# A change to a kernel

A Trainium2 kernel in Tile for eight cores. Each change is traced through the code before it is run; then its result is given, and at the end why.

## The inputs

From the reference program:

~~~python
kernel_name = 'mk_sandwich_d2_jaxref_r4_734202'
~~~

The reference program's inputs, by name, type and shape, before any split over the cores:

~~~text
L0_attn_x: bfloat16 [4, 1024, 256]
L0_attn_Wq: bfloat16 [256, 256]
L0_attn_Wk: bfloat16 [256, 256]
L0_attn_Wv: bfloat16 [256, 256]
L0_ffn_theta: bfloat16 [256, 256]
L0_ffn_phi: bfloat16 [256, 256]
L0_ffn_theta_noise: bfloat16 [256, 256]
L0_ffn_phi_noise: bfloat16 [256, 256]
L1_attn_w_qkv: bfloat16 [3, 16, 16, 256]
L1_attn_w_o: bfloat16 [256, 256]
L1_ffn_w1_w: bfloat16 [1024, 256]
L1_ffn_w1_s: bfloat16 [1024]
L1_ffn_w2_w: bfloat16 [1024, 256]
L1_ffn_w2_s: bfloat16 [1024]
L1_ffn_h1_w: bfloat16 [1024, 1024]
L1_ffn_h1_s: bfloat16 [1024]
L1_ffn_h2_w: bfloat16 [1024, 1024]
L1_ffn_h2_s: bfloat16 [1024]
L1_ffn_w3_w: bfloat16 [256, 1024]
L1_ffn_w3_s: bfloat16 [256]
~~~

## The kernel

This version passes the check below.

~~~python
import math
from contextlib import ExitStack
import ml_dtypes
import numpy as np
import concourse.bass as bass
import concourse.tile as tile
from concourse import mybir
BF = mybir.dt.bfloat16
F32 = mybir.dt.float32
ACT = mybir.ActivationFunctionType
ALU = mybir.AluOpType
AX = mybir.AxisListType
GROUPS = [list(range(8))]
LAG = 3
EPS = 1e-5
ALL8 = ("core_a", "core_b", "hbm")
def input_shard_spec():
    return {
        "L0_attn_x": (("core_a", "core_b"), None, None),
        "L1_ffn_w1_w": (ALL8, None),
        "L1_ffn_w2_w": (ALL8, None),
        "L1_ffn_h1_w": (ALL8, None),
        "L1_ffn_h2_w": (ALL8, None),
        "L1_ffn_w3_w": (None, ALL8),
        "L1_ffn_w1_s": (ALL8,),
        "L1_ffn_w2_s": (ALL8,),
        "L1_ffn_h1_s": (ALL8,),
        "L1_ffn_h2_s": (ALL8,),
    }
def const_table():
    t = np.zeros((2, 128, 192), np.float32)
    i = np.arange(128)
    q = np.arange(64)
    for j in range(2):
        ok = (i[None, :] <= i[:, None]) if j == 1 else (i[None, :] < i[:, None])
        t[j, :, 0:128] = np.where(ok, 0.0, -1e30)
        t[j, 0:64, 128:192] = q[:, None] <= q[None, :]
        t[j, 64:128, 128:192] = (q[:, None] <= q[None, :]) if j == 1 else (q[:, None] < q[None, :])
    return t.astype(ml_dtypes.bfloat16)
def static_table():
    t = np.zeros((128, 264), np.float32)
    i = np.arange(128)
    t[:, 0:128] = np.eye(128)
    t[:, 128:256] = np.where(i[None, :] <= i[:, None], 0.0, -1e30)
    t[:, 256:264] = i[:, None] // 16 == np.arange(8)[None, :]
    return t.astype(ml_dtypes.bfloat16)
def kernel(tc, ins, outs):
    nc = tc.nc
    out = outs[0]
    V, S, P, G, D = nc.vector, nc.scalar, nc.tensor, nc.gpsimd, nc.sync
    with (
        tc.sbuf_pool(name="cst", bufs=1) as cst,
        tc.sbuf_pool(name="wk", bufs=2) as wk,
        tc.psum_pool(name="ps", bufs=1) as ps,
    ):
        def psA(shape, dt=F32, name="pa"):
            return ps.tile(shape, dt, name=name, tag="pa", bufs=3)
        def psS(shape, dt=F32, name="pS"):
            return ps.tile(shape, dt, name=name, tag="pS", bufs=2)
        def copy(eng, out, in_):
            (eng.copy if eng is S else eng.tensor_copy)(out=out, in_=in_)
        jd = D.partition_id() % 2
        pid_v = V.partition_id()
        jv = pid_v % 2
        jp = P.partition_id() % 2
        jg = G.partition_id() % 2
        ctab = nc.inline_tensor(const_table(), name="ctab")
        stab = nc.inline_tensor(static_table(), name="stab")
        xb = cst.tile([128, 4, 2, 256], BF, name="xb", tag="g0")
        x_src = ins["L0_attn_x"][0].rearrange("(w p two) d -> p w two d", p=128, two=2)
        CS = cst.tile([128, 264], BF, name="CS")
        for w in range(2):
            D.dma_start(out=xb[:, 2 * w:2 * w + 2], in_=x_src[:, 2 * w:2 * w + 2])
            if w == 0:
                D.dma_start(out=CS[:], in_=stab[:])
        ang = [cst.tile([128, 2, 512], BF, name=f"ang{n}") for n in range(2)]
        D.dma_start(out=ang[1][:, 0], in_=ins["L0_ffn_phi"].rearrange("(b p) d -> p b d", p=128))
        D.dma_start(out=ang[1][:, 1], in_=ins["L0_ffn_phi_noise"].rearrange("(b p) d -> p b d", p=128))
        C = cst.tile([128, 192], BF, name="C")
        D.dma_start(out=C[:], in_=ctab[bass.ds(jd, 1)].rearrange("o p c -> (o p) c"))
        ident = CS[:, 0:128]
        mbias = [CS[:, 128:256], C[:, 0:128]]
        hmask = CS[:, 256:264]
        mask01 = C[:, 128:192]
        def load(nm, src, shape, eng, dt=BF):
            t = cst.tile(shape, dt, name=nm)
            eng.dma_start(out=t[:], in_=src)
            return t
        e0 = cst.tile([128, 4096], BF, name="e0", tag="hs1")
        e1 = cst.tile([128, 4096], BF, name="e1", tag="hs0")
        wqk_n = e1[:, 0:1024].rearrange("p (n b d) -> p n b d", n=2, b=2)
        S.dma_start(out=wqk_n[:, 0], in_=ins["L0_attn_Wq"].rearrange("(b p) d -> p b d", p=128))
        S.dma_start(out=wqk_n[:, 1], in_=ins["L0_attn_Wk"].rearrange("(b p) d -> p b d", p=128))
        S.dma_start(out=ang[0][:, 0], in_=ins["L0_ffn_theta"].rearrange("(b p) d -> p b d", p=128))
        S.dma_start(out=ang[0][:, 1], in_=ins["L0_ffn_theta_noise"].rearrange("(b p) d -> p b d", p=128))
        wv_n = load("wv_n", ins["L0_attn_Wv"].rearrange("(b p) d -> p b d", p=128), [128, 2, 256], S)
        wqkv_n = e1[:, 2048:3584].rearrange("p (b m) -> p b m", b=6)
        D.dma_start(out=wqkv_n, in_=ins["L1_attn_w_qkv"].rearrange("q h k m -> (q h k) m").rearrange("(b p) m -> p b m", p=128))
        wo_n = load("wo_n", ins["L1_attn_w_o"].rearrange("(b p) d -> p b d", p=128), [128, 2, 256], D)
        w12_n = cst.tile([128, 2, 256], BF, name="w12_n")
        D.dma_start(out=w12_n[:, 0], in_=ins["L1_ffn_w1_w"][:])
        D.dma_start(out=w12_n[:, 1], in_=ins["L1_ffn_w2_w"][:])
        h_n = cst.tile([128, 2, 1024], BF, name="h_n", tag="g1")
        D.dma_start(out=h_n[:, 0], in_=ins["L1_ffn_h1_w"][:])
        D.dma_start(out=h_n[:, 1], in_=ins["L1_ffn_h2_w"][:])
        sc_b = cst.tile([128, 6], BF, name="sc_b")
        D.dma_start(out=sc_b[:, 4:6], in_=ins["L1_ffn_w3_s"].rearrange("(b p) -> p b", p=128))
        w3_n = load("w3_n", ins["L1_ffn_w3_w"].rearrange("(b p) i -> p b i", p=128), [128, 2, 128], D)
        for n, k in enumerate(["w1_s", "w2_s", "h1_s", "h2_s"]):
            D.dma_start(out=sc_b[:, n:n + 1], in_=ins["L1_ffn_" + k].rearrange("(p b) -> p b", b=1))
        epsb = cst.tile([128, 1], F32, name="epsb")
        V.memset(epsb[:], EPS)
        floor = cst.tile([128, 1], F32, name="floor")
        V.memset(floor[:], 2.0 ** -60)
        csT = cst.tile([128, 2, 512], BF, name="csT")
        MAGIC = 12582912.0
        bia = cst.tile([128, 2], F32, name="bia")
        G.memset(bia[:, 0:1], 0.25)
        G.memset(bia[:, 1:2], MAGIC)
        S.preload_act_table_set("silu_and_others")
        def mean_var(src, mv):
            st = wk.tile([128, 6], F32, name="st", tag="st", bufs=8)
            V.bn_stats(out=st[:], in_=src)
            V.bn_aggr(out=mv, in_=st[:])
        def rstd_of(var, n, eps=True):
            r = wk.tile([128, n], F32, name="rstd", tag="rstd", bufs=8)
            S.activation(out=r[:], in_=var, func=ACT.Ln, bias=epsb[:] if eps else 0.0)
            S.activation(out=r[:], in_=r[:], func=ACT.Exp, scale=-0.5)
            return r
        def rstd_newton(var, n, eps=True, between=lambda n: None):
            v, y, t = (wk.tile([128, n], F32, name="nw" + c, tag="nw" + c, bufs=4) for c in "vyt")
            if eps:
                V.tensor_scalar(out=v[:], in0=var, scalar1=EPS, scalar2=None, op0=ALU.add)
                var = v[:]
            between(0)
            V.tensor_scalar(out=t[:].bitcast(mybir.dt.int32), in0=var.bitcast(mybir.dt.int32), scalar1=1, scalar2=None, op0=ALU.arith_shift_right)
            between(1)
            V.tensor_scalar(out=y[:].bitcast(mybir.dt.int32), in0=t[:].bitcast(mybir.dt.int32), scalar1=-1, scalar2=0x5F3759DF, op0=ALU.mult, op1=ALU.add)
            for i in range(2):
                between(2 + 3 * i)
                V.scalar_tensor_tensor(out=t[:], in0=y[:], scalar=-0.5, in1=y[:], op0=ALU.mult, op1=ALU.mult)
                between(3 + 3 * i)
                V.tensor_tensor(out=t[:], in0=t[:], in1=var, op=ALU.mult)
                between(4 + 3 * i)
                V.scalar_tensor_tensor(out=y[:], in0=t[:], scalar=1.5, in1=y[:], op0=ALU.add, op1=ALU.mult)
            return y
        def transpose_group(blocks, dst, eng):
            pt = psA([128, len(blocks), 128], BF, name="wtp")
            for i, b in enumerate(blocks):
                P.transpose(out=pt[:, i], in_=b, identity=ident)
            copy(eng, dst, pt[:])
        wqkT = e1[:, 1024:2048].rearrange("p (n b d) -> p n b d", n=2, b=2)
        A = cst.tile([128, 2, 256], BF, name="A")
        xn = e0[:, 0:2048].rearrange("p (w s d) -> p w s d", s=2, w=4)
        xnT = e0[:, 2048:4096].rearrange("p (k s q) -> p k s q", k=2, s=2)
        GT = cst.tile([128, 2, 512], BF, name="GT")
        xo = cst.tile([128, 4, 256], BF, name="xo")
        mv0 = [cst.tile([128, 4, 2], F32, name=f"mv0{h}") for h in range(2)]
        ta, tu = ([wk.tile([128, 512], F32, name=f"ang_{c}", tag="f2k", bufs=4) for _ in range(2)] for c in "au")
        def stat(hf, i):
            mean_var(xb[:, 2 * hf + i // 2, i % 2], mv0[hf][:, i])
        def norm(hf, r0):
            for i in range(4):
                V.tensor_scalar(out=xn[:, 2 * hf + i // 2, i % 2], in0=xb[:, 2 * hf + i // 2, i % 2],
                                scalar1=mv0[hf][:, i, 0:1], scalar2=r0[:, i:i + 1], op0=ALU.subtract, op1=ALU.mult)
        def xpose(hf):
            for s in range(2):
                transpose_group([xn[:, 2 * hf + w, s, 128 * k:128 * (k + 1)] for k in range(2) for w in range(2)],
                                xnT[:, :, s, 256 * hf:256 * hf + 256].rearrange("p k (w q) -> p k w q", w=2), S)
        def turns(n):
            S.activation(out=ta[n][:], in_=ta[n][:], func=ACT.Identity, scale=1.0 / (2 * math.pi), bias=bia[:, 0:1] if n == 0 else 0.0)
            S.activation(out=tu[n][:], in_=ta[n][:], func=ACT.Identity, bias=bia[:, 1:2])
        def gram(hf):
            for jb in range(2):
                pG = psA([128, 256], name="pG")
                for ib in range(2):
                    P.matmul(out=pG[:], lhsT=A[:, ib, 128 * jb:128 * (jb + 1)],
                             rhs=xnT[:, ib, bass.ds(jp, 1), 256 * hf:256 * (hf + 1)].rearrange("p o q -> p (o q)"), start=ib == 0, stop=ib == 1)
                copy(S if jb else V, GT[:, jb, 256 * hf:256 * (hf + 1)], pG[:])
        ET = mybir.EngineType
        with tc.manual_schedule(engines={ET.Activation, ET.Pool, ET.DVE, ET.PE}):
            for n in range(2):
                transpose_group([wqk_n[:, n, ib, 128 * db:128 * (db + 1)] for db in range(2) for ib in range(2)],
                                wqkT[:, n].rearrange("p a (b q) -> p (a b) q", b=2), S)
            for n in range(2):
                G.tensor_tensor(out=ta[n][:], in0=ang[n][:, 0], in1=ang[n][:, 1], op=ALU.add)
            G.tensor_copy(out=xo[:], in_=xb[:, :, bass.ds(jg, 1)].rearrange("p w o d -> p w (o d)"))
            for i in range(4):
                stat(0, i)
            r0 = rstd_newton(mv0[0][:, :, 1], 4, between=lambda n: stat(1, n // 2) if n % 2 == 0 and n < 8 else None)
            for ib in range(2):
                pA = psA([128, 256])
                for db in range(2):
                    P.matmul(out=pA[:], lhsT=wqkT[:, 0, db, 128 * ib:128 * (ib + 1)], rhs=wqkT[:, 1, db], start=db == 0, stop=db == 1)
                S.mul(out=A[:, ib], in_=pA[:], mul=1.0 / 16)
            turns(0)
            norm(0, r0)
            xpose(0)
            r1 = rstd_newton(mv0[1][:, :, 1], 4)
            norm(1, r1)
            turns(1)
            xpose(1)
            for n in range(2):
                V.scalar_tensor_tensor(out=ta[n][:], in0=tu[n][:], scalar=-MAGIC, in1=ta[n][:], op0=ALU.add, op1=ALU.subtract)
            S.activation(out=tu[0][:], in_=ta[0][:], func=ACT.Sin, scale=-6.283185)
            sin1 = S.activation(out=csT[:, :, 256:512], in_=ta[1][:].rearrange("p (b o) -> p b o", b=2), func=ACT.Sin, scale=-6.283185)
            G.tensor_scalar(out=csT[:, :, 0:256], in0=tu[0][:].rearrange("p (b o) -> p b o", b=2), scalar1=-1.0, scalar2=None, op0=ALU.add)
            S.preload_act_table_set("natural_log_exp_and_others")
            gram(0)
            gram(1)
            last_of = {e: [i for i in nc.cur_bb.bb.instructions if i.engine == e][-1] for e in (ET.Activation, ET.Pool, ET.DVE, ET.PE)}
        def centre(dst, src, eng, nm):
            for b in range(2):
                mv = cst.tile([128, 2], F32, name=f"cm_{nm}{b}")
                mean_var(src[b], mv[:])
                eng.tensor_scalar(out=dst[b], in0=src[b], scalar1=mv[:, 0:1], scalar2=None, op0=ALU.subtract)
        def post_ln(src, res, dst, var_extra=None, rstd=rstd_of, evac=False):
            mv = wk.tile([128, 2], F32, name="mv", tag="mv", bufs=8)
            mean_var(src, mv[:])
            if evac:
                e = wk.tile([128, 256], F32, name="evac", tag="z", bufs=3)
                S.copy(out=e[:], in_=src)
                src = e[:]
            if var_extra is not None:
                V.tensor_tensor(out=mv[:, 1:2], in0=mv[:, 1:2], in1=var_extra, op=ALU.add)
            r = rstd(mv[:, 1:2], 1, eps=var_extra is None)
            V.scalar_tensor_tensor(out=dst, in0=src, scalar=r[:], in1=res, op0=ALU.mult, op1=ALU.add)
        def pre_norm_T(x, dst, eng, rstd=rstd_of):
            mv = wk.tile([128, 2], F32, name="mvp", tag="mv", bufs=8)
            mean_var(x, mv[:])
            r = rstd(mv[:, 1:2], 1)
            xnb = wk.tile([128, 256], BF, name="xnb", tag="xnb", bufs=3)
            V.tensor_scalar(out=xnb[:], in0=x, scalar1=mv[:, 0:1], scalar2=r[:], op0=ALU.subtract, op1=ALU.mult)
            transpose_group([xnb[:, 128 * k:128 * (k + 1)] for k in range(2)], dst, eng)
        x2 = [cst.tile([128, 256], F32, name=f"x2_{t}") for t in range(4)]
        x2kv = [cst.tile([128, 2, 2, 2, 64], BF, name=f"x2kv{t}") for t in range(4)]
        xs = [cst.tile([128, 2, 128], BF, name=f"xs{t}") for t in range(4)]
        xall = [cst.tile([128, 8, 256], BF, name=f"xall{t}") for t in range(4)]
        def layer0(t):
            nk = 128 * (t + 1)
            sp = psS([128, 2, 512])
            for s in range(2):
                for k in range(2):
                    P.matmul(out=sp[:, s, 0:nk], lhsT=GT[:, k, 128 * t:128 * (t + 1)], rhs=xnT[:, k, s, 0:nk], start=k == 0, stop=k == 1)
                    if k == 0:
                        P.matmul(out=sp[:, s, nk - 128:nk], lhsT=ident, rhs=mbias[s], start=False, stop=False, skip_group_check=True)
            nm = wk.tile([128, 1], F32, name="nm", bufs=4)
            V.tensor_reduce(out=nm[:], in_=sp[:, :, 0:nk], axis=AX.XY, op=ALU.max, negate=True)
            yield
            pr = wk.tile([128, 2, 512], BF, name="pr")
            sm = wk.tile([128, 1], F32, name="sm", bufs=4)
            with tc.issue_after(sin1.ins):
                S.activation(out=pr[:, :, 0:nk], in_=sp[:, :, 0:nk], func=ACT.Exp, bias=nm[:], accum_out=sm[:])
            yield
            prT = wk.tile([128, 2, 4, 128], BF, name="prT")
            pt = psA([128, 2, 4, 128], BF, name="prt")
            for s in range(2):
                for w in range(t + 1):
                    P.transpose(out=pt[:, s, w], in_=pr[:, s, 128 * w:128 * (w + 1)], identity=ident)
            for s in range(2):
                copy(V if s else S, prT[:, s, 0:t + 1], pt[:, s, 0:t + 1])
            yield
            U = wk.tile([128, 2, 128], BF, name="U")
            pu = psA([128, 2, 128], name="pu")
            for db in range(2):
                for s in range(2):
                    for w in range(t + 1):
                        P.matmul(out=pu[:, db], lhsT=xn[:, w, s, 128 * db:128 * (db + 1)], rhs=prT[:, s, w],
                                 start=(s == 0 and w == 0), stop=(s == 1 and w == t))
            copy(S, U[:], pu[:])
            yield
            py = ps.tile([128, 256], F32, name="py", tag="pa", bufs=3)
            for db in range(2):
                P.matmul(out=py[:], lhsT=U[:, db], rhs=wv[:, db], start=db == 0, stop=db == 1)
            se = wk.tile([128, 1], F32, name="se", bufs=4)
            V.tensor_scalar(out=se[:], in0=sm[:], scalar1=sm[:], scalar2=EPS, op0=ALU.mult, op1=ALU.mult)
            x1 = wk.tile([128, 256], F32, name="x1", bufs=4)
            post_ln(py[:], xo[:, t], x1[:], var_extra=se[:], evac=True)
            yield
            x1T = wk.tile([128, 2, 128], BF, name="x1T", bufs=2)
            pre_norm_T(x1[:], x1T[:], S)
            yield
            pf = psS([128, 512], name="pf")
            for k in range(2):
                P.matmul(out=pf[:], lhsT=x1T[:, k], rhs=csT[:, k], start=k == 0, stop=k == 1)
            sq = wk.tile([128, 512], F32, name="sq", tag="f2k", bufs=4)
            S.activation(out=sq[:], in_=pf[:], func=ACT.Square)
            z = wk.tile([128, 256], F32, name="z", tag="z", bufs=3)
            G.tensor_tensor(out=z[:], in0=sq[:, 0:256], in1=sq[:, 256:512], op=ALU.add)
            S.activation(out=z[:], in_=z[:], func=ACT.Ln, bias=floor[:])
            S.activation(out=z[:], in_=z[:], func=ACT.Exp, scale=0.5)
            yield
            mv = wk.tile([128, 2], F32, name="mvz", tag="mv", bufs=8)
            mean_var(z[:], mv[:])
            r = rstd_of(mv[:, 1:2], 1)
            x2s = wk.tile([128, 256], F32, name="x2s", bufs=3)
            V.scalar_tensor_tensor(out=x2s[:], in0=z[:], scalar=r[:], in1=x1[:], op0=ALU.mult, op1=ALU.add)
            sh = wk.tile([128, 1], F32, name="sh", bufs=4)
            G.tensor_tensor(out=sh[:], in0=mv[:, 0:1], in1=r[:], op=ALU.mult)
            G.tensor_scalar(out=x2[t][:], in0=x2s[:], scalar1=sh[:], scalar2=None, op0=ALU.subtract)
            yield
            pre_norm_T(x2s[:], xs[t][:], S)
            with tc.collective(replica_groups=GROUPS, shared_outs=[xall[t][:]], sems=1, stream=f"xc{t}") as cc:
                inc = cc.remote_dma_broadcast_einops(
                    xall[t][:], xs[t][:].rearrange("p k q -> p (k q)"), remote_sem=cc.sems[0], repeat="R p f -> S p R f")
                cc.wait_inc(cc.sems[0], inc, acquire=[xall[t][:]])
            V.tensor_copy(out=x2kv[t][:, :, :, 0], in_=xs[t][:].rearrange("p k (b q) -> p k b q", b=2))
            yield
            V.tensor_copy(out=x2kv[t][:, :, :, 1],
                          in_=xall[t][:].rearrange("p (a j) f -> p a j f", j=2)[:, bass.ds(pid_v // 2, 1), bass.ds(1 - jv, 1)].rearrange("p a j (k b q) -> p (a j k) b q", k=2, b=2))
            yield
        wqkvT = cst.tile([128, 2, 768], BF, name="wqkvT")
        woT = cst.tile([128, 2, 256], BF, name="woT")
        wo_c = cst.tile([128, 2, 256], BF, name="wo_c")
        send = cst.tile([128, 22, 128], BF, name="send")
        wall = cst.tile([128, 8, 22, 128], BF, name="wall")
        w3_s = cst.tile([128, 2, 128], BF, name="w3_s")
        w3_c = cst.tile([128, 2, 128], BF, name="w3_c")
        def wtp(blocks, dst, eng):
            pt = ps.tile([128, len(blocks), 128], BF, name="wtp2", tag="acc", bufs=1)
            for i, b in enumerate(blocks):
                P.transpose(out=pt[:, i], in_=b, identity=ident)
            copy(eng, dst, pt[:])
        scf = cst.tile([128, 6], F32, name="scf")
        def weights():
            V.tensor_copy(out=scf[:], in_=sc_b[:])
            V.tensor_scalar(out=w12_n[:, 0], in0=w12_n[:, 0], scalar1=scf[:, 0:1], scalar2=None, op0=ALU.mult)
            V.tensor_scalar(out=w12_n[:, 1], in0=w12_n[:, 1], scalar1=scf[:, 1:2], scalar2=0.5, op0=ALU.mult, op1=ALU.mult)
            for n in range(2):
                V.tensor_scalar(out=h_n[:, n], in0=h_n[:, n], scalar1=scf[:, 2 + n:3 + n], scalar2=None, op0=ALU.mult)
            for k in range(2):
                wtp([wqkv_n[:, b, 128 * k:128 * (k + 1)] for b in range(6)], wqkvT[:, k].rearrange("p (b q) -> p b q", b=6), S if k else V)
                yield
            wtp([wo_n[:, b, 128 * k:128 * (k + 1)] for k in range(2) for b in range(2)],
                wo_c[:].rearrange("p k (b q) -> p (k b) q", b=2), S)
            centre([woT[:, b] for b in range(2)], [wo_c[:, b] for b in range(2)], G, "wo")
            yield
            wtp([w12_n[:, n, 128 * k:128 * (k + 1)] for n in range(2) for k in range(2)], send[:, 0:4], V)
            yield
            for n in range(2):
                wtp([h_n[:, n, 128 * k:128 * (k + 1)] for k in range(8)], send[:, 4 + 8 * n:12 + 8 * n], V if n else S)
                yield
            for b in range(2):
                S.activation(out=w3_s[:, b], in_=w3_n[:, b], func=ACT.Copy, scale=scf[:, 4 + b:5 + b])
            wtp([w3_s[:, b] for b in range(2)], w3_c[:], S)
            mv3 = cst.tile([128, 2], F32, name="mv3")
            mean_var(w3_c[:].rearrange("p b q -> p (b q)"), mv3[:])
            G.tensor_scalar(out=send[:, 20:22], in0=w3_c[:], scalar1=mv3[:, 0:1], scalar2=None, op0=ALU.subtract)
            yield
        late = tc.issue_after(last_of[ET.Pool])
        late.__enter__()
        hm = cst.tile([128, 8, 128], BF, name="hm")
        G.tensor_copy(out=hm[:], in_=hmask.unsqueeze(2).to_broadcast([128, 8, 128]))
        peh = [cst.tile([128, 8, 128], BF, name=f"peh{n}") for n in range(2)]
        for n in range(2):
            G.memset(peh[n][:], 0.0)
        kT = [cst.tile([128, 2, 2, 128], BF, name=f"kT{t}") for t in range(4)]
        va = [cst.tile([128, 2, 16, 17], BF, name=f"va{t}") for t in range(4)]
        for t in range(4):
            G.memset(va[t][:], 1.0)
        late.__exit__(None, None, None)
        x3 = [cst.tile([128, 256], F32, name=f"x3_{t}") for t in range(4)]
        x3T = [cst.tile([128, 2, 256], BF, name=f"x3T{t}") for t in range(2)]
        qms = {}
        last_exp = [None]
        def qkv_q(t):
            pq = psA([128, 2, 128], name="pq")
            for T in range(2):
                for k in range(2):
                    P.matmul(out=pq[:, T], lhsT=wqkvT[:, k, 128 * T:128 * (T + 1)], rhs=xs[t][:, k], start=k == 0, stop=k == 1)
            qs = wk.tile([128, 2, 128], BF, name="qs")
            V.tensor_scalar(out=qs[:], in0=pq[:], scalar1=0.25, scalar2=None, op0=ALU.mult)
            qms[t] = qm = wk.tile([128, 2, 8, 128], BF, name="qm")
            for T in range(2):
                (V if t < 2 else G).tensor_tensor(out=qm[:, T], in0=hm[:], in1=qs[:, T].unsqueeze(1).to_broadcast([128, 8, 128]), op=ALU.mult)
        def qkv_kv(t):
            e = S if t < 2 else V
            pk = psA([128, 2, 256], name="pk")
            for T in range(2):
                for k in range(2):
                    P.matmul(out=pk[:, T], lhsT=wqkvT[:, k, 256 + 128 * T:256 + 128 * (T + 1)],
                             rhs=x2kv[t][:, k].rearrange("p b s q -> p (b s q)"), start=k == 0, stop=k == 1)
            copy(e, kT[t][:].rearrange("p T b q -> p T (b q)"), pk[:])
            pv = psA([128, 2, 256], name="pv")
            for b in range(2):
                for k in range(2):
                    P.matmul(out=pv[:, b], lhsT=x2kv[t][:, k, b].rearrange("p s q -> p (s q)"), rhs=wqkvT[:, k, 512:768], start=k == 0, stop=k == 1)
            copy(e, va[t][:, :, :, 0:16], pv[:].rearrange("p b (h c) -> p b h c", c=16))
        def attend(t, acc, hooks):
            qm = qms[t]
            units = [(kb, T) for kb in range(2 * t + 2) for T in range(2)]
            pend = []
            def scores(kb, T):
                half = kb == 2 * t + 1
                q0 = 64 if half else 0
                sp = psS([128, 8, 128], name="sp")
                for g in range(2):
                    P.matmul(out=sp[:, 4 * g:4 * g + 4, q0:128], lhsT=kT[kb // 2][:, T, kb % 2],
                             rhs=qm[:, T, 4 * g:4 * g + 4, q0:128], start=True, stop=True)
                pe = peh[T] if half else wk.tile([128, 8, 128], BF, name="pe", bufs=4)
                last_exp[0] = S.activation(out=pe[:, :, q0:128], in_=sp[:, :, q0:128], func=ACT.Exp)
                if kb >= 2 * t:
                    V.tensor_tensor(out=pe[:, :, q0:q0 + 64], in0=pe[:, :, q0:q0 + 64],
                                    in1=mask01.unsqueeze(1).to_broadcast([128, 8, 64]), op=ALU.mult)
                return pe
            def values(kb, T, pe):
                for h in range(8):
                    P.matmul(out=acc[:, 8 * T + h], lhsT=pe[:, h], rhs=va[kb // 2][:, kb % 2, 8 * T + h],
                             start=kb == 0 and T == 0 and h == 0, stop=kb == 2 * t + 1, skip_group_check=True)
            for n, (kb, T) in enumerate(units):
                pend.append((kb, T, scores(kb, T)))
                if len(pend) > 1:
                    values(*pend.pop(0))
                if n in hooks:
                    hooks[n]()
                yield
            values(*pend.pop(0))
        def finish_a(t, acc):
            rc = wk.tile([128, 16], F32, name="rc")
            V.reciprocal(out=rc[:], in_=acc[:, :, 16])
            at = wk.tile([128, 16, 16], BF, name="at")
            V.tensor_tensor(out=at[:], in0=acc[:, :, 0:16], in1=rc[:].unsqueeze(2).to_broadcast([128, 16, 16]), op=ALU.mult)
            return at[:].rearrange("p h c -> p (h c)")
        def finish_b(t, atf, rstd=rstd_of):
            aT = wk.tile([128, 2, 128], BF, name="aT")
            transpose_group([atf[:, 128 * k:128 * (k + 1)] for k in range(2)], aT[:], V)
            po = psA([128, 256], name="po")
            for k in range(2):
                P.matmul(out=po[:], lhsT=aT[:, k], rhs=woT[:, k], start=k == 0, stop=k == 1)
            post_ln(po[:], x2[t][:], x3[t][:], rstd=rstd)
        def finish_c(t, rstd=rstd_of):
            pre_norm_T(x3[t][:], x3T[t // 2][:, :, 128 * (t % 2):128 * (t % 2) + 128], V, rstd=rstd)
        hs = [cst.tile([128, 8, 512], BF, name=f"h{n}", tag=f"hs{n % 2}") for n in range(1, 3)]
        hs.insert(0, None)
        def gate(rs, t0, t1, busy=False):
            n, m = 128 * (t1 - t0), len(rs)
            c0, q0 = 128 * t0, 128 * (t0 % 2)
            if busy:
                pp = [psA([128, m, n], name=f"p{i}") for i in (1, 2)]
            else:
                p12 = psS([128, 2, 512], name="p12")
                pp = [p12[:, i, 0:m * n].rearrange("p (m n) -> p m n", m=m) for i in range(2)]
            for i in range(2):
                for j, r in enumerate(rs):
                    for k in range(2):
                        P.matmul(out=pp[i][:, j], lhsT=wall[:, r, 2 * i + k], rhs=x3T[t0 // 2][:, k, q0:q0 + n], start=k == 0, stop=k == 1)
            a = wk.tile([128, m, n], F32, name="th", tag="f2k", bufs=4)
            S.activation(out=a[:], in_=pp[0][:], func=ACT.Tanh, scale=0.5)
            V.scalar_tensor_tensor(out=a[:], in0=a[:], scalar=1.0, in1=pp[0][:], op0=ALU.add, op1=ALU.mult)
            V.tensor_tensor(out=hs[0][:, rs[0]:rs[0] + m, c0:c0 + n], in0=pp[1][:], in1=a[:], op=ALU.mult)
        def hidden(n, rs, t0, t1):
            w, m = 128 * (t1 - t0), len(rs)
            c0 = 128 * t0
            ph = psS([128, m, w], name="ph")
            for j, r in enumerate(rs):
                for k in range(8):
                    P.matmul(out=ph[:, j], lhsT=wall[:, r, 4 + 8 * n + k], rhs=hs[n][:, k, c0:c0 + w], start=k == 0, stop=k == 7)
            return S.activation(out=hs[n + 1][:, rs[0]:rs[0] + m, c0:c0 + w], in_=ph[:], func=ACT.Gelu)
        def groups(n):
            return [list(range(i, i + n)) for i in range(0, 8, n)]
        N = rstd_newton
        tail = []
        def attn_main():
            qkv_q(0)
            qkv_q(1)
            qkv_kv(0)
            qkv_kv(1)
            yield
            prev = None
            for t in range(4):
                acc = ps.tile([128, 16, 17], F32, name="acc", tag="acc", bufs=1)
                hooks = {}
                if t == 1:
                    hooks[4] = lambda: (qkv_q(2), qkv_kv(2))
                if t == 2:
                    hooks[1] = lambda: (qkv_q(3), qkv_kv(3))
                if t:
                    b = 1 if t == 3 else 3
                    hooks[b] = lambda t=t, a=prev: finish_b(t - 1, a, rstd=N)
                    hooks[b + 2] = lambda t=t: finish_c(t - 1, rstd=N)
                if t == 3:
                    hs[0] = cst.tile([128, 8, 512], BF, name="h0", tag="hs0")
                    for i, rs in enumerate(groups(2)):
                        hooks[6 + 2 * i] = lambda rs=rs: gate(rs, 0, 2, busy=True)
                yield from attend(t, acc, hooks)
                prev = finish_a(t, acc)
            tail.append(prev)
        with ExitStack() as st:
            for i in last_of.values():
                st.enter_context(tc.issue_after(i))
            wv = cst.tile([128, 2, 256], BF, name="wv")
            centre([wv[:, b] for b in range(2)], [wv_n[:, b] for b in range(2)], G, "wv")
            wgen, agen = weights(), attn_main()
            first, second = [[layer0(t) for t in p] for p in ((0, 1), (2, 3))]
            n = 0
            while first or second:
                for g in first + (second if n >= LAG else []):
                    if next(g, g) is g:
                        (first if g in first else second).remove(g)
                n += 1
                if n <= 2 or n > 7:
                    next(wgen, None)
                if not first:
                    for _ in range(4):
                        next(agen)
            for _ in wgen:
                pass
        last_send = [i for i in nc.cur_bb.bb.instructions if 'RemoteDMA' in type(i).__name__ and i.engine == ET.Pool][-1]
        with tc.issue_after(last_send), tc.collective(replica_groups=GROUPS, shared_outs=[wall[:]], sems=1, stream="wc") as cc:
            inc = cc.remote_dma_broadcast_einops(
                wall[:].rearrange("p r b q -> p r (b q)"), send[:].rearrange("p b q -> p (b q)"), remote_sem=cc.sems[0], repeat="R p f -> S p R f")
            cc.wait_inc(cc.sems[0], inc, acquire=[wall[:]])
        for _ in agen:
            pass
        with tc.issue_after(last_exp[0].ins):
            S.preload_act_table_set("gelu_and_others")
        for i, rs in enumerate(groups(4)):
            gate(rs, 2, 3)
            if i == 0:
                finish_b(3, tail[0], rstd=N)
                finish_c(3, rstd=N)
        for rs in groups(2):
            hidden(0, rs, 0, 2)
        for rs in groups(4):
            gate(rs, 3, 4)
        for rs in groups(2):
            hidden(0, rs, 2, 4)
        gat = [cst.tile([128, 8, 256], BF, name=f"gat{t}", tag=f"g{t}") for t in range(4)]
        def last(t, rstd):
            pf = ps.tile([128, 256], F32, name="pf3", tag="acc", bufs=1)
            for k in range(8):
                P.matmul(out=pf[:], lhsT=hs[2][:, k, 128 * t:128 * (t + 1)], rhs=wall[:, k, 20:22].rearrange("p b q -> p (b q)"), start=k == 0, stop=k == 7)
            o = wk.tile([128, 256], BF, name="o", bufs=4)
            post_ln(pf[:], x3[t][:], o[:], rstd=rstd)
            with tc.collective(replica_groups=GROUPS, shared_outs=[gat[t][:]], sems=1, stream=f"gc{t}") as cc:
                inc = cc.remote_dma_broadcast_einops(gat[t][:], o[:], remote_sem=cc.sems[0], repeat="R p f -> S p R f")
                cc.wait_inc(cc.sems[0], inc, acquire=[gat[t][:]])
            dst = out.rearrange("b (w p two) d -> w p b two d", p=128, two=2)[t]
            (D if t % 2 == 0 else S).dma_start(out=dst, in_=gat[t][:].rearrange("p (b two) d -> p b two d", two=2))
        todo = []
        for t0, t1 in ((0, 2), (2, 3), (3, 4)):
            for i, rs in enumerate(groups(2 // (t1 - t0) * 2 if t1 - t0 == 1 else 2)):
                g = hidden(1, rs, t0, t1)
                if i == 0:
                    for t in todo:
                        last(t, rstd_newton)
            todo = range(t0, t1)
        with tc.issue_after(g.ins):
            S.preload_act_table_set("natural_log_exp_and_others")
        last(3, rstd_of)
~~~

## The check

Each version is built for the chip and then run in the instruction-level simulator with its race detector on. The run must end, and the outputs must be finite and agree with the reference within bounds. A version can fail by a data race, a semaphore race, a deadlock, NaN or inf, wrong values, a read of memory that it has not written, or a refusal by the build. The simulator fills memory that was never written with NaN and refuses most reads of bytes that still belong to an earlier tile. Tile gives a tile its slot at its first write; tiles of one tag take their slots in the order in which the code first writes them, while other ready work may be reordered; a deadlock over slots is found when the kernel is built. The race detector takes semaphore waits and drains, with what follows from them, as order. Queue order serves between TensorE's matmuls and transposes, except in the row-tile case below; on another engine it does not order a compute instruction's write after an earlier compute instruction's read, whatever the distance. It also counts as data races, when nothing orders them, two engines on one PSUM bank and 32-partition quadrant, reads included; two matmuls from different row tiles of one tiling mode into one bank and quadrant; and two Pool instructions in which different Q7 cores both read or both write the same 16 partitions, the cores being counted from each operand's start partition. A wait on an engine's compute instruction covers its earlier compute instructions. Most reads of SBUF or PSUM bytes last written under another tensor's name are refused, padding included.

## Change 1, to the kernel above

~~~diff
--- before.py
+++ after.py
@@ -178,6 +178,7 @@
                              rhs=xnT[:, ib, bass.ds(jp, 1), 256 * hf:256 * (hf + 1)].rearrange("p o q -> p (o q)"), start=ib == 0, stop=ib == 1)
                 copy(S if jb else V, GT[:, jb, 256 * hf:256 * (hf + 1)], pG[:])
         ET = mybir.EngineType
+        dummy = cst.tile([128, 2], F32, name="dummy")
         with tc.manual_schedule(engines={ET.Activation, ET.Pool, ET.DVE, ET.PE}):
             for n in range(2):
                 transpose_group([wqk_n[:, n, ib, 128 * db:128 * (db + 1)] for db in range(2) for ib in range(2)],
@@ -185,6 +186,7 @@
             for n in range(2):
                 G.tensor_tensor(out=ta[n][:], in0=ang[n][:, 0], in1=ang[n][:, 1], op=ALU.add)
             G.tensor_copy(out=xo[:], in_=xb[:, :, bass.ds(jg, 1)].rearrange("p w o d -> p w (o d)"))
+            V.memset(dummy[:, bass.ds(jv, 1)], 0.0)
             for i in range(4):
                 stat(0, i)
             r0 = rstd_newton(mv0[0][:, :, 1], 4, between=lambda n: stat(1, n // 2) if n % 2 == 0 and n < 8 else None)
@@ -488,6 +490,7 @@
         with ExitStack() as st:
             for i in last_of.values():
                 st.enter_context(tc.issue_after(i))
+            st.enter_context(tc.manual_schedule(engines={ET.DVE, ET.Activation}))
             wv = cst.tile([128, 2, 256], BF, name="wv")
             centre([wv[:, b] for b in range(2)], [wv_n[:, b] for b in range(2)], G, "wv")
             wgen, agen = weights(), attn_main()
@@ -498,7 +501,7 @@
                     if next(g, g) is g:
                         (first if g in first else second).remove(g)
                 n += 1
-                if n <= 2 or n > 7:
+                if n <= 2 or n >= 5:
                     next(wgen, None)
                 if not first:
                     for _ in range(4):
~~~

### Trace

1. Hunks in order.
   - `dummy = cst.tile([128, 2], F32)`: 8 bytes per partition, its own tag.
   - `V.memset(dummy[:, bass.ds(jv, 1)], 0.0)`: a DVE write at a register-held column inside the first manual block.
   - `tc.manual_schedule(engines={ET.DVE, ET.Activation})` joins the ExitStack: `centre(wv)`, `layer0`, `weights()` and part of `attn_main` keep traced order on DVE and ACT. Tags touched: pa, pS, acc and the wk tags.
   - `n >= 5` replaces `n > 7`: the trips on which `weights()` advances, hence the order in tag `acc`.

2. Is the new memset legal? `jv` is `pid_v % 2` from `V.partition_id()`, so the register belongs to the issuing engine. Columns 0 and 1 both lie inside [128, 2], fp32 offsets 0 or 4 are aligned, and the target is SBUF. The other column stays unwritten, but no line reads `dummy`, so no NaN can enter. The space growth is one padded 32-byte slot. A sum of the listed tiles gives about 208,150 of about 212,800 bytes, so several KiB remain against 32.

3. `last_of` takes the last DVE instruction of the block. The memset stands before `stat(0, 0)`, so `gram(1)`'s copy remains last. No edge moves.

4. Advances of `weights()`: two yields for wqkv, one for wo, one for w12, two for h, one for w3, so seven pieces. Trips now used: 1, 2, 5, 6, 7, 8, 9. Previously: 1, 2, 8 to 12.

5. Where does attention begin? `layer0` has ten yields, so `first` empties on trip 11, when `agen` takes four steps: qkv, then units 0, 1, 2 of `attend(0)`. The first write of `acc` comes with unit 1, through `values`.

6. Could tag `acc`, bufs=1, close a cycle under fixed order? Under the old pacing the w3 `wtp2` would be traced on trip 12, after `acc` of t=0 was opened, and at that point before `finish_a(0)`; its ACT copy would then precede the DVE/ACT work that ends `acc`. With the new pacing `wtp2` of w3 is written and copied on trip 9, two trips before. Each earlier `wtp2` is copied within its own piece. `acc` for t=1 follows `finish_a(0)`, which reads the old one. The tag is consecutive.

7. Do the two pairs of `layer0` hold too many slots in traced order? The second pair runs three trips later.
   - pS (2): `sp` for t=0,1 on trip 1, read by Exp on trip 2; t=2,3 on trips 4 and 5; `pf` on trips 7 and 10, read by Square at once. `attend` takes pS from trip 11, each `sp` read by its Exp immediately.
   - pr (2): trips 2 to 3 and 5 to 6. prT (2): 3 to 4 and 6 to 7. U (2): 4 to 5 and 7 to 8. x1T (2): 6 to 7 and 9 to 10.
   - z (3): trip 7 opens z for t=0,1; trip 8 reads both before t=2's `evac`. Trip 10 opens two, read on trip 11.
   - x2s (3): 8 to 9 and 11 to 12. x1, sm, nm, se, sh have four slots for four tiles.
   - pa (3), st, mv, rstd and f2k (4) end within their own stage.

8. The attention part under fixed order: trips 11 to 14 make 16 steps, reaching unit 2 of `attend(2)`. qm[2] is made at step 10, after `attend(0)` released qm[0]; qm[3] at step 15, after `attend(1)`. `pe` has four slots with at most two pending. x2kv[2] is completed on trip 13 before step 10, and x2kv[3] likewise before step 15. No later tile is needed by an earlier line.

9. Can the cross-core exchange stall? The `x2kv ... 1` copy on DVE waits for `xall[t]` from peers. For its data each peer's send needs only its own `xs[t]`, traced a stage before the copy on every core. For t=0 and t=1 both sends on trip 9 precede both copies on trip 10. No core waits on a line behind its own wait. The inner engine of `wait_inc` is not printed.

10. Data order: the same operands meet the same dependency tracking, and `send` is still complete before the `wc` broadcast, since `for _ in wgen` runs out and the collective reads `send`. Arithmetic is unchanged. PSUM tags still need 3 + 4 + 1 = 8 banks.

11. Forecast: no fault found. The riskiest point is tag `acc` under fixed DVE/ACT order; `if n <= 2 or n >= 5` closes it by ending `weights()` on trip 9, before `attend(0)` opens the slot on trip 11. The residue of doubt is how manual order treats the collective's inner instructions. A pass is expected.

Verdict before the run: it passes the check (chance of passing: 82 in 100).

### Result

The version passed the check.

## Why change 1 passed

A near version deadlocked:

~~~text
concourse.bass_interp.DeadlockException: Deadlock detected!
Tile sp_967 (needed by I-968, InstMatmult from kernel.py::400) is waiting for a slot of tag 'pS' of pool 'ps' (bufs=2); all of that tag's slots are held by sp_936, sp_962.
Tile wtp2_927 (needed by I-928, InstMatmult from kernel.py::324) is waiting for a slot of tag 'acc' of pool 'ps' (bufs=1); all of that tag's slots are held by acc_853.
If the tiles on a line above must be live at the same time, raise bufs= for their tag or give some of them another tag.
Core 0, ins I-929, InstMatmult from kernel.py::324 deadlocked waiting for instruction I-928, InstMatmult from kernel.py::324 to start in instruction I-929
[cut]
~~~

From that version to this one:

~~~diff
--- before.py
+++ after.py
@@ -502,5 +502,5 @@
                         (first if g in first else second).remove(g)
                 n += 1
-                if n <= 2 or n > 7:
+                if n <= 2 or n >= 5:
                     next(wgen, None)
                 if not first:
~~~

The place most likely to break is tag `acc` (`bufs=1`), shared by `wtp2` and the attention accumulator, once `tc.manual_schedule(engines={ET.DVE, ET.Activation})` fixes DVE and ACT order.

`if n <= 2 or n >= 5` advances `weights()` on trips 1, 2 and 5 to 9. The w3 `wtp2` is written and copied on trip 9. `attend(0)` first writes `acc` on trip 11, in unit 1.

The near version's `n > 7` advances on 1, 2 and 8 to 12. On trip 12 the w3 `wtp2` is traced after `acc` opened, before step 5 of `agen` runs unit 3 and step 6 runs `finish_a(0)`. That matches "Tile wtp2_927 … waiting for a slot of tag 'acc'", held by acc_853. The ACT copy of `wtp2` precedes unit 3's Exp, yet `acc` is freed only after that Exp. Unread score tiles then fill `pS`: sp_967 waits on sp_936 and sp_962, which likely are the blocked units' scores.

In the starting kernel the pacing was also `n > 7`, but ACT and DVE work there was not fixed, so later Exps could pass the copy.

The deciding rule comes from the code and the message: a one-slot tag's holder must be able to finish without work fixed behind the next claimant.

On a chip. No chip run of this version is shown, and a pass in the simulator leaves that open.

The trace in hindsight. The forecast was right. Step 6 decided it and described the near version's cycle: w3 on trip 12, `acc` open, the ACT copy in front of what ends it. The trip counts of steps 4, 5, 7 and 8 recount correctly, as do the 8 PSUM banks of step 10.

Step 2 is false in one number: "about 208,150". The printed tiles, padded to 32 bytes, sum to 207,648, or 207,680 with `dummy`, below about 212,800.

Step 9 left the engine of `wait_inc` open. By default it executes nothing and holds no engine; later accesses to `acquire=` buffers wait, here the DVE copy from `xall[t]`. The pass settles step 11's doubt about manual order beside the collectives for the check.

To carry over. When a change fixes an engine's order over code that interleaves generators, list by trip the first write and last read of each tile in a one-slot tag. Check that no claimant's copy stands, on the fixed engine, in front of work the current holder still needs.
